# A change to a kernel

A Trainium2 kernel in raw Bass. Each change is traced through the code before it is run; then its result is given, and at the end why.

## The inputs

The reference program's inputs, by name, type and shape:

~~~text
x: float32 [4, 1024, 512]
ctx_1024: float32 [4, 1024, 512]
itok_BxS_8_8191: int32 [4, 1024]
itok_BxS2_1_8191: int32 [4, 1024]
mask_BxSxS2_if1: int32 [4, 1024, 1024]
g_xattn: float32 [1]
g_ffn: float32 [1]
L0_xattn_W_q: float32 [512, 512]
L0_xattn_W_k: float32 [512, 512]
L0_xattn_W_v: float32 [512, 512]
L0_xattn_W_o: float32 [512, 512]
L0_ffn_gamma_light: float32 [512]
L0_ffn_wq_light: float32 [512, 512]
L0_ffn_wkv_light: float32 [512, 1024]
L0_ffn_wo_light: float32 [512, 512]
L0_ffn_q_routing_token: float32 [512]
L0_ffn_kv_routing_token: float32 [512]
L0_ffn_gamma_heavy: float32 [512]
L0_ffn_wq_heavy: float32 [512, 512]
L0_ffn_wkv_heavy: float32 [1024, 512]
L0_ffn_wo_heavy: float32 [512, 512]
~~~

## The kernel

This version passes the check below. Parts that the changes do not touch are left out, as marked.

~~~python
from contextlib import ExitStack
import numpy as np
import concourse.bass as bass
from concourse import mybir
F32 = mybir.dt.float32
F16 = mybir.dt.float16
I32 = mybir.dt.int32
ALU = mybir.AluOpType
ACT = mybir.ActivationFunctionType
AX = mybir.AxisListType
P = 128
B, S, D = 4, 1024, 512
NT = S // P
KT = D // P
XH, XD = 16, D // 16
GH = P // XD
NG = XH // GH
FH, FD = 8, D // 8
HP = FH // 2
NQ = 512
LN_EPS = 1e-5
# ... lines 22 to 35 left out
    def sem(self, name):
        return self.ctx.enter_context(self.nc.semaphore(f"{self.phase}_{name}"))
def prime(eng, *sems):
    for sem in sems:
        eng.sem_inc(sem, 1)
def after(eng, sem, count):
    eng.wait_ge(sem, count + 1)
def alone(eng, passed):
    eng.sem_inc(passed, 1)
class Chain:
    def __init__(self, eng, sem, base=0):
        self.eng, self.sem, self.base, self.n = eng, sem, base, 0
    def mark(self, ins):
        ins.then_inc(self.sem, 1)
        self.n += 1
        return self.base + self.n
    def wait(self):
        self.eng.wait_ge(self.sem, self.base + self.n)
def prepare_weights(nc, t, keep):
    with ExitStack() as ctx:
        m = Memory(nc, ctx, "w")
        natural = m.sb("natural", [P, 6, KT, D])
        turned = m.sb("turned", [P, 6, KT, D])
# ... lines 59 to 76 left out
        def _(sp):
# ... lines 78 to 90 left out
            for i in range(3):
                for g in range(NG):
                    sp.dma_start(t["xattn_wt"][g, i], turned[:, i, :, g * P:(g + 1) * P]).then_inc(stored, 16)
            sp.dma_start(t["xattn_wo_t"], turned[:, 3]).then_inc(stored, 16)
            for hp in range(HP):
                half, at = hp // 2, (hp % 2) * 2 * P
                cols = turned[:, 4 + half, :, at:at + 2 * P].rearrange("p k (h s d) -> p k h s d", h=2, s=2)
                for s in range(2):
                    for h in range(2):
                        sp.dma_start(t["heavy_wt"][hp, 1 + s, :, :, h * FD:(h + 1) * FD],
                                     cols[:, :, h, s]).then_inc(stored, 16)
# ... lines 102 to 105 left out
            sp.wait_ge(stored, 16 * (3 * NG + 1 + HP * 4 + HP + 1))
        @block.gpsimd
        def _(pool):
            nc.gpsimd.memset(keep["ident"][:], 0.0).then_inc(ident_made, 1)
# ... lines 110 to 113 left out
            nc.gpsimd.memset(keep["minus_half"][:], -0.5).then_inc(consts_made, 1)
# ... lines 115 to 124 left out
        def _(act):
# ... lines 126 to 132 left out
            act.activation(keep["gates"][:], gate_in[:], ACT.Tanh).then_inc(gated, 1)
            for n in range(N_TURN):
# ... lines 135 to 137 left out
                if which >= 4:
                    act.activation(dst, tp[:, n % 2].rearrange("p o c -> p (o c)"), ACT.Copy,
                                   scale=gam[:, 1, kt:kt + 1]).then_inc(copied, 1)
# ... lines 141 to 143 left out
        def _(dve):
# ... lines 145 to 151 left out
            for o in range(KT):
                dve.tensor_scalar(natural[:, 0, o], natural[:, 0, o], q_scale[:, o:o + 1], None,
                                  ALU.mult).then_inc(scaled, 1)
            dve.wait_ge(small_loaded, 64)
            for k in range(KT):
                dve.tensor_scalar(wqh[:, k], wqh[:, k], gam[:, 1, k:k + 1], -float(FD) ** -0.5,
                                  ALU.mult, ALU.mult).then_inc(scaled, 1)
                for i in range(3):
                    dve.tensor_scalar(light_w[:, i, k], light_w[:, i, k], gam[:, 0, k:k + 1], None,
                                      ALU.mult).then_inc(scaled, 1)
        @block.tensor
        def _(pe):
# ... lines 164 to 166 left out
            for n in range(N_TURN):
# ... lines 168 to 170 left out
                for o in range(KT):
                    ins = pe.transpose(tp[:, n % 2, o], natural[:, which, o, kt * P:(kt + 1) * P], keep["ident"][:])
                ins.then_inc(transposed, 1)
def cross_attention(nc, t, keep, batches=B):
    with ExitStack() as ctx:
        m = Memory(nc, ctx, "x")
        ctx_t = m.sb("ctx_t", [P, KT, S])
        xn_t = m.sb("xn_t", [P, KT, S])
        dist = m.sb("dist", [P, NT, S])
        prob = m.sb("prob", [P, 3, S])
        prob_t = m.sb("prob_t", [P, 2, GH, NT, 2 * P])
        attn_t = m.sb("attn_t", [P, NG, S])
        w_qk = m.sb("w_qk", [P, 2, KT, P])
        w_v = m.sb("w_v", [P, KT, P])
        part = m.sb("part", [P, 2, S], F16)
        q_stack = m.sb("q_stack", [P, 2, GH, S], F16)
        k_stack = m.sb("k_stack", [P, 2, GH, S], F16)
# ... lines 188 to 193 left out
        den_t = m.sb("den_t", [P, 2 * P])
        stats = m.sb("stats", [P, NT, 6])
        mean_var = m.sb("mean_var", [P, NT, 2])
        small = m.sb("small", [P, 6, NT])
        route = m.sb("route", [P, 2, NT])
# ... lines 199 to 213 stand in the diff
        spare_ps = m.ps("spare_ps", [P, 512])
        x_in, c_in, mask_in, pos_in = m.sem("x_in"), m.sem("c_in"), m.sem("mask_in"), m.sem("pos_in")
        x_again, k_in, out_stored = m.sem("x_again"), m.sem("k_in"), m.sem("out_stored")
        q_in = [m.sem(f"q_in{c}") for c in range(2)]
        w_qk_in, w_v_in, w_o_in = m.sem("w_qk_in"), m.sem("w_v_in"), m.sem("w_o_in")
        dve_did, pool_did = m.sem("dve_did"), m.sem("pool_did")
        turned, turned_out = m.sem("turned"), m.sem("turned_out")
        qk_made, v_made = m.sem("qk_made"), m.sem("v_made")
        high_done, low_done, v_out = m.sem("high_done"), m.sem("low_done"), m.sem("v_out")
        scored, biased, exped = m.sem("scored"), m.sem("biased"), m.sem("exped")
        turn_a, turn_b, out_a, out_b = m.sem("turn_a"), m.sem("turn_b"), m.sem("out_a"), m.sem("out_b")
# ... lines 225 to 231 stand in the diff
        ALL = NG * STEPS
        PER_PAIR = 2 * GH
        GP = STEPS // PER_PAIR
# ... lines 235 to 245 stand in the diff
        ATTEND_AT = {1: (0, 3), 2: (3, 6), 5: (6, NT)}
        def window_of(n, stage):
            for w, at in enumerate(WINDOW_AT):
                first = n - stage
                if first >= 0 and first % PER_PAIR == at:
                    g, pair = divmod(first // PER_PAIR, GP)
                    kind = WINDOWS[2 * pair + w]
                    if kind and (kind[0] == "v" or g + 1 < NG):
# ... lines 254 to 258 left out
        def _(sp):
# ... lines 260 to 263 left out
            def stack_up(b, g, kind, c):
                after(sp, low_done, b * QK_PARTS + qk_part(g, kind, c) + 1)
                cols = slice(0, S) if kind == "k" else slice(c * 512, (c + 1) * 512)
                for r in range(4):
                    for j in range(GH):
                        which = r // 2 if kind == "k" else r % 2
                        stack = k_stack if kind == "k" else q_stack
                        sp.dma_start(stack[r * XD:(r + 1) * XD, g % 2, j, cols],
# ... lines 272 to 277 stand in the diff
                sp.dma_start(xs, t["x"][bass.ds(b, 1)].rearrange("a (t p) d -> p (a t) d", p=P)).then_inc(x_in, 16)
                sp.dma_start(kpos_i, t["itok_BxS2_1_8191"][bass.ds(b, 1)].to_broadcast([P, S])).then_inc(pos_in, 16)
                sp.dma_start(pos_i[:], t["itok_BxS_8_8191"][bass.ds(b, 1)].rearrange("a (t p) -> p (a t)", p=P),
                             allow_slow_non_contiguous=True).then_inc(pos_in, 16)
                sp.dma_start(mask, t["mask_BxSxS2_if1"][bass.ds(b, 1)].rearrange("a (t p) s -> p (a t) s", p=P)
# ... lines 283 to 286 left out
                for g in range(NG):
                    if g + 1 < NG:
                        sp.wait_ge(qk_made, b * QK_PARTS + 4 * g + 4)
                        load_qk(g + 1)
                        sp.wait_ge(v_made, b * V_PARTS + 2 * g + 2)
                        load_v(g + 1)
# ... lines 293 to 320 stand in the diff
                    cols = q % NT * GH
                    nc.gpsimd.tensor_scalar(den[:, q % 2], row_sum[:, cols:cols + GH], 1.0, 1.0,
                                            ALU.add, ALU.mult).then_inc(den_made, 1)
                    after(pool, den_turned, b * NG * NT + max(q - 1, 0))
                    pool.wait_ge(inverted, b * NG * NT + q + 1)
                    alone(pool, passed)
# ... lines 327 to 337 stand in the diff
                        act.wait_ge(turned, b * TURNS + first + i + 1)
                        act.activation(dst[:, :, i * P:(i + 1) * P], turn_ps[:, i % 2], ACT.Copy).then_inc(turned_out, 1)
                def high(g, kind, c, src):
                    act.wait_ge(qk_made, b * QK_PARTS + qk_part(g, kind, c) + 1)
                    if kind == "q" and c == 0:
                        act.wait_ge(k_in, (b * NG + g + 1) * 256)
                    elif kind == "k" and c == 0:
                        if g:
                            for h in range(2):
                                act.wait_ge(q_in[h], (b * NG + g) * 256)
                        else:
                            after(act, scored, b * ALL)
                    act.activation(part[:, 0, c * 512:(c + 1) * 512], src, ACT.Copy).then_inc(high_done, 1)
                def expo(n):
                    after(act, biased, b * ALL + n + 1)
                    s = n % STEPS
                    act.activation(prob[:, n % 3], prob[:, n % 3], ACT.Exp, scale=-1.0, bias=neg_max[:, s:s + 1],
                                   accum_out=row_sum[:, s:s + 1]).then_inc(exped, 1)
                def inverse_out(pair):
                    after(act, den_turned, b * NG * NT + 2 * pair + 2)
                    after(act, normed, b * PAIRS + pair)
                    act.activation(den_t[:], spare_ps[:, 0:2 * P], ACT.Copy).then_inc(den_out, 1)
                turn_out(0, ctx_t)
                turn_out(NT, xn_t)
# ... lines 362 to 367 stand in the diff
                        expo(n + 1)
                    if n % PER_PAIR == 0:
                        after(act, attended, b * PAIRS + max(pair - 1, 0))
                    act.wait_ge(turn_a, b * ALL + n + 1)
                    half = n // GH % 2
                    act.activation(prob_t[:, pair % 2, n % GH, 0:4, half * P:(half + 1) * P], turn_ps[:, 0],
                                   ACT.Copy).then_inc(out_a, 1)
# ... lines 375 to 377 left out
                    if w and w[1] == "v":
                        act.wait_ge(v_made, b * V_PARTS + 2 * w[0] + w[2] + 1)
                        after(act, attended, b * PAIRS + w[0] * GP)
                        act.activation(v_g[:, 4 * w[2]:4 * w[2] + 4], spare_ps[:].rearrange("p (i o) -> p i o", o=P),
                                       ACT.Copy).then_inc(v_out, 1)
# ... lines 383 to 407 stand in the diff
                    dve.tensor_tensor(part[:, 1, cols], src, part[:, 0, cols], ALU.subtract).then_inc(low_done, 1)
                def bias(n):
                    g, s = divmod(n, STEPS)
                    qt, j = divmod(s, GH)
                    after(dve, scored, b * ALL + n + 1)
                    if n >= 3:
                        dve.wait_ge(turn_b, b * ALL + n - 2)
                    alone(dve, passed)
                    dve.tensor_tensor_reduce(out=prob[:, n % 3], in0=dist[:, qt], in1=score_ps[:, n % 2],
                                             scale=keep["slopes"][:, g * GH + j:g * GH + j + 1], scalar=3.0e38,
                                             op0=ALU.add, op1=ALU.min,
                                             accum_out=neg_max[:, s:s + 1]).then_inc(biased, 1)
                def invert(q):
                    dve.wait_ge(den_made, b * NG * NT + q + 1)
                    after(dve, widened, b * NG * NT + max(q - 1, 0))
                    dve.reciprocal(inv[:, q % 2], den[:, q % 2]).then_inc(inverted, 1)
                def norm(pair):
                    g, at = divmod(pair, GP)
                    after(dve, attended, b * PAIRS + pair + 1)
                    after(dve, den_out, b * PAIRS + pair + 1)
# ... lines 428 to 434 stand in the diff
                dve.wait_ge(mask_in, (b + 1) * 16)
                for i in range(NT):
                    done.mark(dve.tensor_scalar(dist[:, i], mask[:, i], 0.0, MASKED, ALU.is_equal, ALU.mult))
                done.wait()
                for i in range(NT):
                    done.mark(dve.scalar_tensor_tensor(dist[:, i], kpos_neg, pos_f[:, i:i + 1], dist[:, i],
                                                       ALU.add, ALU.add))
# ... lines 442 to 449 stand in the diff
                        bias(n + 2)
                    if at == 0:
                        after(dve, attended, b * PAIRS + max(pair - 1, 0))
                    dve.wait_ge(turn_b, b * ALL + n + 1)
                    half = n // GH % 2
                    dve.tensor_copy(prob_t[:, pair % 2, n % GH, 4:8, half * P:(half + 1) * P], turn_ps[:, 1]
                                    ).then_inc(out_b, 1)
                    if n and n % GH == 0:
                        invert(n // GH - 1)
                    if at == 6 and pair:
                        norm(pair - 1)
                    w = window_of(n, 2)
                    if w and w[1] != "v":
# ... lines 463 to 504 stand in the diff
                    if k == KT - 1:
                        ins.then_inc(qk_made, 1)
                def fill(w, stage):
                    g, kind, c = w
                    if stage == 0:
                        if kind == "v":
                            after(pe, low_done, b * QK_PARTS + 4 * g + 4)
                            pe.wait_ge(w_v_in, (b * NG + g + 1) * 16)
                            if c:
                                pe.wait_ge(v_out, b * V_PARTS + 2 * g + 1)
                        else:
                            pe.wait_ge(v_out, b * V_PARTS + 2 * g)
                            after(pe, low_done, b * QK_PARTS + qk_part(g, kind, c))
                            pe.wait_ge(w_qk_in, (b * NG + g + 1) * 16)
                        after(pe, den_out, b * PAIRS + done_pairs[0])
# ... lines 520 to 530 left out
                def score(n):
                    g, s = divmod(n, STEPS)
# ... lines 533 to 535 left out
                    if s == 0:
                        pe.wait_ge(k_in, (b * NG + g + 1) * 256)
                        pe.wait_ge(q_in[0], (b * NG + g + 1) * 256)
                    if s == STEPS // 2:
                        pe.wait_ge(q_in[1], (b * NG + g + 1) * 256)
                    for c in range(2):
                        ins = pe.matmul(score_ps[:, n % 2, c * 512:(c + 1) * 512], q_stack[:, g % 2, j, qt * P:(qt + 1) * P],
                                        k_stack[:, g % 2, j, c * 512:(c + 1) * 512], start=True, stop=True)
                    ins.then_inc(scored, 1)
# ... lines 545 to 550 left out
                def attend(pair, first, last):
# ... lines 552 to 561 left out
                    if last == NT:
                        ins.then_inc(attended, 1)
# ... lines 564 to 567 left out
                pe.wait_ge(dve_did, b * DVE_BATCH + 3 * NT + 1)
                turn_rows(NT, xs)
                after(pe, turned_out, b * TURNS + 2 * NT)
                pe.wait_ge(w_qk_in, (b * NG + 1) * 16)
                after(pe, x1_made, b * NT)
                for n, (kind, c) in enumerate((("k", 0), ("k", 1), ("q", 0), ("q", 1))):
                    for k in range(KT):
                        project(0, kind, c, score_ps[:, n // 2, c * 512:(c + 1) * 512], k)
# ... lines 576 to 579 left out
                for n in range(ALL):
# ... lines 581 to 583 left out
                    for h, (sem, out) in enumerate(((turn_a, out_a), (turn_b, out_b))):
                        after(pe, out, b * ALL + n)
                        for k in range(4):
                            ins = pe.transpose(turn_ps[:, h, k], prob[:, n % 3, (4 * h + k) * P:(4 * h + k + 1) * P],
                                               keep["ident"][:])
# ... lines 589 to 600 left out
                    for stage in range(2):
                        w = window_of(n, stage)
                        if w:
                            fill(w, stage)
                attend(PAIRS - 1, 0, NT)
                turn_inverses(PAIRS - 1)
# ... lines 607 to 623 stand in the diff
        W = D // P
        w_qkv = m.sb("w_qkv", [P, 3, KT, D])
        w_o = m.sb("w_o", [P, KT, D])
        y_t = m.sb("y_t", [P, 2, KT, D])
        x1 = m.sb("x1", [P, 2, W, D])
        qk_t = m.sb("qk_t", [P, 2, 2, KT, D])
# ... lines 630 to 632 left out
        attn_t = m.sb("attn_t", [P, 2, HP, P])
# ... lines 634 to 636 left out
        score_ps = m.ps("score_ps", [P, 2, HP, P])
        turn_ps = m.ps("turn_ps", [P, 2, HP, P])
# ... lines 639 to 641 left out
        G = 2 * B
        s = keep["route_s"][:].rearrange("p w b t -> p (w b) t")
        log_k, minus_a, part_max, s_max = (m.sb(name, [P, G]) for name in ("log_k", "minus_a", "part_max", "s_max"))
        most, most_k, part_sum, log_sum = (m.sb(name, [P, G]) for name in ("most", "most_k", "part_sum", "log_sum"))
        x, e, score_f, rest = (m.sb(name, [P, G, NT]) for name in ("x", "e", "score_f", "rest"))
# ... lines 647 to 649 left out
        hit = m.sb("hit", [P, S])
# ... lines 651 to 653 left out
        CH = NT // 2
        rows = m.sb("rows", [P, 2, CH, D])
# ... lines 656 to 659 left out
        projected, proj_out = m.sem("projected"), m.sem("proj_out")
        scored, topped, shifted, exped = m.sem("scored"), m.sem("topped"), m.sem("shifted"), m.sem("exped")
        summed, inverted, scaled = m.sem("summed"), m.sem("inverted"), m.sem("scaled")
        turned, turned_out, attended, attn_out = m.sem("turned"), m.sem("turned_out"), m.sem("attended"), m.sem("attn_out")
        out_made, result = m.sem("out_made"), m.sem("result")
        dve_did, top_parts, top_all, stepped = m.sem("dve_did"), m.sem("top_parts"), m.sem("top_all"), m.sem("stepped")
# ... lines 666 to 671 left out
        passed = m.sem("passed")
# ... lines 673 to 675 left out
        ALL = 2 * W
# ... lines 677 to 679 left out
        RANKS = {1: 6, 2: 6, 3: 6, 4: 4, 5: 4, 6: 3, 7: 3}
# ... lines 681 to 688 left out
        def batches(eng, body):
# ... lines 690 to 695 left out
        def _(sp):
# ... lines 697 to 713 left out
            def body(b, last):
# ... lines 715 to 717 left out
                else:
# ... lines 719 to 721 left out
                    sp.dma_start(all_scores[:], t["scores"].unsqueeze(0).to_broadcast([P, B * NT, P])).then_inc(scores_in, 16)
                for half in range(2):
# ... lines 724 to 728 left out
                    sp.dma_start(t["mid"][bass.ds(b, 1), half * D:(half + 1) * D]
                                 .rearrange("a (t p) d -> p (a t) d", p=P), x1[:, half]).then_inc(stored[half], 16)
# ... lines 731 to 742 left out
        def _(pool):
            def scale(nw, w):
# ... lines 745 to 748 left out
            def scatter(b):
                pool.wait_ge(ranked, b + 1)
                for i in range(NT):
# ... lines 752 to 754 left out
                    nc.gpsimd.indirect_dma_start(
                        t["q_rows"], bass.IndirectOffsetOnAxis(keep["place"][:, b, i:i + 1], 0),
                        rows[:, c, i % CH], None, bounds_check=B * NQ - 1, oob_is_err=False).then_inc(scattered[c], 16)
# ... lines 758 to 764 left out
            nc.gpsimd.partition_all_reduce(s_max[:], part_max[:], P, bass.bass_isa.ReduceOp.max).then_inc(top_all, 1)
# ... lines 766 to 771 left out
        def _(act):
# ... lines 773 to 783 left out
            def expo(nw, w):
                after(act, shifted, nw + 1)
                act.activation(prob[:, w % 2], prob[:, w % 2], ACT.Exp, scale=float(FD) ** -0.5).then_inc(exped, 1)
            def body(b, last):
                for w in range(ALL):
# ... lines 789 to 806 left out
                    act.activation(prob_t[:, w % 2], turn_ps[:], ACT.Copy).then_inc(turned_out, 1)
# ... lines 808 to 812 left out
                    act.activation(attn_t[:, w % 2], attn_ps[:], ACT.Copy).then_inc(attn_out, 1)
# ... lines 814 to 824 left out
        def _(dve):
            prime(dve, result, shifted)
            def shift(nw, w):
                after(dve, scored, nw + 1)
                dve.reduce_max(top[:, w % 2], heads(score_ps[:]), AX.X).then_inc(topped, 1)
# ... lines 830 to 832 left out
                dve.tensor_tensor(heads(prob[:, w % 2]), heads(score_ps[:]),
                                  top[:, w % 2].unsqueeze(2).to_broadcast([P, FH, P]), ALU.subtract).then_inc(shifted, 1)
# ... lines 835 to 839 left out
            def clip(j):
# ... lines 841 to 845 left out
                step.wait()
# ... lines 847 to 852 left out
            def renew(j):
                dve.wait_ge(r_logged, j + 1)
                dve.wait_ge(stepped, (j + 1) * MARKS)
                dve.tensor_tensor(minus_a[:], log_sum[:], most_k[:], ALU.add).then_inc(renewed, 1)
            own = Chain(dve, dve_did)
            def final_scores():
                dve.wait_ge(renewed, ITERS - 1)
                own.mark(dve.tensor_tensor(x[:], s, wide(minus_a[:]), ALU.subtract))
                own.wait()
                dve.tensor_scalar(x[:], x[:], 0.0, None, ALU.min).then_inc(final_set, 1)
            def factors():
                dve.wait_ge(r_scored, 1)
                own.mark(dve.tensor_scalar(rest[:], score_f[:], -1.0, 1.0, ALU.mult, ALU.add))
                own.wait()
                own.mark(dve.tensor_tensor(keep["factor"][:].rearrange("p w b t -> p (w b) t"), score_f[:], rest[:], ALU.add))
                own.wait()
# ... lines 869 to 873 left out
            def rank_tile(n):
# ... lines 875 to 888 left out
                own.wait()
                if i == NT - 1:
                    own.mark(dve.reduce_sum(rank[:, b], counts[:, b * NT:(b + 1) * NT], AX.X))
                    own.wait()
                    own.mark(dve.tensor_scalar(far[:, b], rank[:, b], float(NQ), float(OUT_OF_RANGE), ALU.is_ge, ALU.mult))
                    own.wait()
                    own.mark(dve.scalar_tensor_tensor(far[:, b], rank[:, b], float(b * NQ), far[:, b], ALU.add, ALU.add))
                    own.wait()
                    dve.tensor_copy(keep["place"][:, b], far[:, b]).then_inc(ranked, 1)
            def body(b, last):
                for w in range(ALL):
# ... lines 900 to 919 left out
                    dve.scalar_tensor_tensor(x1[:, half, w % W], proj_ps[:, 1], keep["gates"][:, 1:2],
                                             x1[:, half, w % W], ALU.mult, ALU.add).then_inc(result, 1)
                    if last and w in RANKS:
                        dve.wait_ge(scores_in, 16)
                        first = sum(RANKS[u] for u in RANKS if u < w)
# ... lines 925 to 932 left out
            own.wait()
# ... lines 934 to 941 left out
        def _(pe):
            prime(pe, projected, scored, attended, turned)
            def project(n, half, i, dst):
# ... lines 945 to 950 left out
                ins.then_inc(projected, 1)
# ... lines 952 to 954 left out
            def score(n, nw, w):
# ... lines 956 to 964 left out
                ins.then_inc(scored, 1)
            def body(b, last):
                for w in range(ALL):
# ... lines 968 to 980 left out
                    elif w == 0:
                        pe.wait_ge(r_scored, 1)
                        pe.transpose(sum_ps[0:B * NT, P:2 * P], score_f[:, 0:B].rearrange("p b t -> p (b t)"),
                                     keep["ident"][:]).then_inc(r_turned, 1)
# ... lines 985 to 988 left out
                    ins.then_inc(turned, 1)
# ... lines 990 to 1000 left out
                    ins.then_inc(attended, 1)
# ... lines 1002 to 1024 left out
def heavy_attention(nc, t, keep):
    with ExitStack() as ctx:
        m = Memory(nc, ctx, "h")
        QT = NQ // P
# ... lines 1029 to 1035 left out
        q_stack = m.sb("q_stack", [P, 2, 2, NQ], F16)
        k_stack = m.sb("k_stack", [P, 2, 2, 2, S], F16)
# ... lines 1038 to 1041 left out
        attn_t = m.sb("attn_t", [P, HP, NQ])
# ... lines 1043 to 1048 left out
        score_ps = m.ps("score_ps", [P, 2, S])
        turn_ps = m.ps("turn_ps", [P, 2, 4, P])
# ... lines 1051 to 1057 left out
        scored, topped, exped = m.sem("scored"), m.sem("topped"), m.sem("exped")
        turn_a, turn_b, out_a, out_b = m.sem("turn_a"), m.sem("turn_b"), m.sem("out_a"), m.sem("out_b")
        inverted, widened, inv_turned, inv_out = (m.sem(n) for n in ("inverted", "widened", "inv_turned", "inv_out"))
        attended, normed, projected, proj_out = (m.sem(n) for n in ("attended", "normed", "projected", "proj_out"))
        passed = m.sem("passed")
        block = ctx.enter_context(nc.Block())
        STEPS = QT * 2
        ALL = HP * STEPS
# ... lines 1066 to 1077 left out
        def _(sp):
# ... lines 1079 to 1082 left out
            def stack_up(b, g):
                after(sp, low_done, b * PARTS + 3 * g + 1)
                for h in range(2):
                    rows = slice(h * FD, (h + 1) * FD)
# ... lines 1087 to 1090 left out
                for h in range(2):
                    rows = slice(h * FD, (h + 1) * FD)
# ... lines 1093 to 1096 left out
            with sp.Fori(0, B) as b:
# ... lines 1098 to 1100 left out
                sp.dma_start(y_t[:], t["yn_t"][bass.ds(b, 1)].rearrange("a p k s -> p (a k) s")).then_inc(y_in, 16)
# ... lines 1102 to 1115 left out
        def _(pool):
            prime(pool, widened)
            with pool.Fori(0, B * HP) as it:
# ... lines 1119 to 1121 left out
                nc.gpsimd.tensor_scalar(inv_wide[:], inv[:].unsqueeze(2).to_broadcast([P, QT * 2, FD]),
                                        1.0, 1.0, ALU.mult, ALU.mult).then_inc(widened, 1)
        @block.scalar
        def _(act):
            prime(act, exped, out_a, inv_out, proj_out)
            with act.Fori(0, B) as b:
# ... lines 1128 to 1134 left out
                def expo(n):
# ... lines 1136 to 1139 left out
                    act.activation(prob[:, n % 3], score_ps[:, n % 2], ACT.Exp, scale=-1.0, bias=neg_max[:, g % 2, s:s + 1],
                                   accum_out=row_sum[:, g % 2, s:s + 1]).then_inc(exped, 1)
# ... lines 1142 to 1145 left out
                for i in range(QT):
                    act.wait_ge(rows_turned, b * QT + i + 1)
                    act.activation(xq_t[:, :, i * P:(i + 1) * P], turn_ps[:, i % 2], ACT.Copy).then_inc(rows_turned_out, 1)
# ... lines 1149 to 1151 left out
                for n in range(ALL):
# ... lines 1153 to 1158 left out
                    act.activation(prob_t[:, g % 2, n % 2, 0:4, s // 2 * P:s // 2 * P + P], turn_ps[:, 0],
                                   ACT.Copy).then_inc(out_a, 1)
# ... lines 1161 to 1166 left out
                for i in range(QT):
                    act.wait_ge(projected, b * QT + i + 1)
                    act.activation(out_rows[:, i], score_ps[:, i % 2, 0:D], ACT.Copy).then_inc(proj_out, 1)
        @block.vector
        def _(dve):
            prime(dve, v_out, out_b, normed, low_done)
            with dve.Fori(0, B) as b:
                def low(g, n, src):
                    dve.wait_ge(high_done, b * PARTS + 3 * g + n + 1)
                    cols = slice(n * 512, (n + 1) * 512)
# ... lines 1177 to 1336 left out
def combine(nc, t, keep):
    with ExitStack() as ctx:
        m = Memory(nc, ctx, "c")
        mid = m.sb("mid", [P, B, NT, D])
# ... lines 1341 to 1388 left out
        keep = {
            "ident": m.sb("ident", [P, P]), "ones": m.sb("ones", [P, P]),
            "before": m.sb("before", [P, P]), "after": m.sb("after", [P, P]),
            "minus_half": m.sb("minus_half", [P, NT]), "slopes": m.sb("slopes", [P, XH]),
            "gates": m.sb("gates", [P, 2]), "route_s": m.sb("route_s", [P, 2, B, NT]),
            "factor": m.sb("factor", [P, 2, B, NT]), "q_gate": m.sb("q_gate", [P, B, NT]),
# ... lines 1395 to 1422 left out
~~~

## The check

Each version is built for the chip and then run in the instruction-level simulator with its race detector on. The run must end, and the outputs must be finite and agree with the reference within bounds. A version can fail by a data race, a semaphore race, a deadlock, NaN or inf, wrong values, a read of memory that it has not written, or a refusal by the build. The simulator fills memory that was never written with NaN and refuses most reads of bytes that still belong to an earlier tile. The race detector takes semaphore waits and drains, with what follows from them, as order. Queue order serves between TensorE's matmuls and transposes, except in the row-tile case below; on another engine it does not order a compute instruction's write after an earlier compute instruction's read, whatever the distance. It also counts as data races, when nothing orders them, two engines on one PSUM bank and 32-partition quadrant, reads included; two matmuls from different row tiles of one tiling mode into one bank and quadrant; and two Pool instructions in which different Q7 cores both read or both write the same 16 partitions, the cores being counted from each operand's start partition. A wait on an engine's compute instruction covers its earlier compute instructions. Most reads of SBUF or PSUM bytes last written under another tensor's name are refused, padding included.

## Change 1, to the kernel above

~~~diff
--- before.py
+++ after.py
@@ -199,15 +199,16 @@
         pos_i = m.sb("pos_i", [P, NT], I32)
         pos_f = m.sb("pos_f", [P, NT])
         flat = prob_t[:].rearrange("p a b c d -> p (a b c d)")
-        xs = flat[:, 0:NT * D].rearrange("p (t d) -> p t d", d=D)
-        cs = flat[:, NT * D:2 * NT * D].rearrange("p (t d) -> p t d", d=D)
-        rest = flat[:, 2 * NT * D:]
-        mask = rest.bitcast(I32).rearrange("p (t s) -> p t s", s=S)
-        junk = rest[:, 0:D]
-        tokens = rest[:, D:3 * D].rearrange("p (w d) -> p w d", d=D)
-        wo_t = rest[:, 3 * D:(3 + KT) * D].rearrange("p (k d) -> p k d", d=D)
+        x_rows, x1_rows, xs, cs = (flat[:, i * NT * D:(i + 1) * NT * D].rearrange("p (t d) -> p t d", d=D)
+                                   for i in range(4))
+        mask = dist[:].bitcast(I32)
         kpos_i = prob[:, 0].bitcast(I32)
         kpos_neg = prob[:, 1]
+        assert NG % 2 == 0
+        wo_t = q_stack[:, 0].rearrange("p j s -> p (j s)").bitcast(F32).rearrange("p (k d) -> p k d", d=D)
+        k_memory = k_stack[:, 0].rearrange("p j s -> p (j s)").bitcast(F32)
+        tokens = k_memory[:, 0:2 * D].rearrange("p (w d) -> p w d", d=D)
+        junk = k_memory[:, 2 * D:3 * D]
         score_ps = m.ps("score_ps", [P, 2, S])
         turn_ps = m.ps("turn_ps", [P, 2, KT, P])
         attn_ps = m.ps("attn_ps", [P, 512])
@@ -225,7 +226,9 @@
         den_made, inverted, widened = m.sem("den_made"), m.sem("inverted"), m.sem("widened")
         den_turned, den_out = m.sem("den_turned"), m.sem("den_out")
         attended, normed = m.sem("attended"), m.sem("normed")
-        projected, x1_made = m.sem("projected"), m.sem("x1_made")
+        projected, x1_made, end_did = m.sem("projected"), m.sem("x1_made"), m.sem("end_did")
+        var_set, var_out, square_set, square_out = (m.sem(n) for n in ("var_set", "var_out", "square_set", "square_out"))
+        rows_ready, settled = m.sem("rows_ready"), m.sem("settled")
         passed = m.sem("passed")
         block = ctx.enter_context(nc.Block())
         STEPS = NT * GH
@@ -235,11 +238,8 @@
         PAIRS = ALL // PER_PAIR
         QK_PARTS = NG * 4
         V_PARTS = NG * 2
-        LN_MARKS = 3 * NT + 1
-        TO_END = LN_MARKS + 2 + 2 * NT
-        TO_SQUARES = TO_END + LN_MARKS + NT + 1
-        DVE_BATCH = TO_SQUARES + 2 * NT + 1 + NT
-        POOL_BATCH = 3
+        DVE_BATCH = 3 * NT + 1 + 2 + 2 * NT
+        END_BATCH = 6 * NT + 1
         TURNS = 3 * NT
         WINDOWS = [("v", 0), ("v", 1), ("k", 0), ("k", 1), None, ("q", 0), ("q", 1), None]
         WINDOW_AT = (3, 6)
@@ -272,6 +272,7 @@
                                      part[j * XD:(j + 1) * XD, which, cols]
                                      ).then_inc(k_in if kind == "k" else q_in[c], 16)
             with sp.Fori(0, batches) as b:
+                after(sp, attended, b * PAIRS)
                 load_qk(0)
                 load_v(0)
                 sp.dma_start(cs, t["ctx_1024"][bass.ds(b, 1)].rearrange("a (t p) d -> p (a t) d", p=P)).then_inc(c_in, 16)
@@ -293,28 +294,24 @@
                         stack_up(b, g + 1, "k", 1)
                         stack_up(b, g + 1, "q", 0)
                         stack_up(b, g + 1, "q", 1)
-                after(sp, attended, (b + 1) * PAIRS)
-                sp.dma_start(xs, t["x"][bass.ds(b, 1)].rearrange("a (t p) d -> p (a t) d", p=P)).then_inc(x_again, 16)
+                after(sp, scored, (b + 1) * ALL - STEPS)
                 sp.dma_start(wo_t, t["xattn_wo_t"]).then_inc(w_o_in, 16)
                 for i, n in enumerate(("L0_ffn_q_routing_token", "L0_ffn_kv_routing_token")):
                     sp.dma_start(tokens[:, i], t[n].rearrange("(a n) -> a n", a=1).to_broadcast([P, D])
                                  ).then_inc(w_o_in, 16)
-                sp.wait_ge(dve_did, (b + 1) * DVE_BATCH)
-                sp.dma_start(t["x1"][bass.ds(b, 1)].rearrange("a (t p) d -> p (a t) d", p=P), cs).then_inc(out_stored, 16)
-                sp.dma_start(t["yn"][bass.ds(b, 1)].rearrange("a (t p) d -> p (a t) d", p=P), xs).then_inc(out_stored, 16)
-                after(sp, turned_out, (b + 1) * TURNS)
-                sp.dma_start(t["yn_t"][bass.ds(b, 1)].rearrange("a p k s -> p (a k) s"), xn_t[:]).then_inc(out_stored, 16)
-                sp.wait_ge(out_stored, (b + 1) * 48)
-                alone(sp, passed)
+                after(sp, attended, (b + 1) * PAIRS - 1)
+                sp.dma_start(x_rows, t["x"][bass.ds(b, 1)].rearrange("a (t p) d -> p (a t) d", p=P)).then_inc(x_again, 16)
         @block.gpsimd
         def _(pool):
             prime(pool, widened)
             with pool.Fori(0, batches) as b:
-                def power(slot, at):
-                    pool.wait_ge(dve_did, b * DVE_BATCH + at)
-                    nc.gpsimd.tensor_tensor(small[:, slot + 1], small[:, slot], keep["minus_half"][:], ALU.pow
-                                            ).then_inc(pool_did, 1)
-                power(0, 2 * NT + 1)
+                def power(slot, cols, out_sem):
+                    nc.gpsimd.tensor_tensor(small[:, slot + 1, cols], small[:, slot, cols], keep["minus_half"][:, cols],
+                                            ALU.pow).then_inc(out_sem, 1)
+                pool.wait_ge(dve_did, b * DVE_BATCH + 2 * NT + 1)
+                power(0, slice(0, NT), pool_did)
+                pool.wait_ge(out_stored, b * 48 + 16)
+                alone(pool, settled)
                 for q in range(NG * NT):
                     pool.wait_ge(exped, b * ALL + (q + 1) * GH)
                     alone(pool, passed)
@@ -327,11 +324,18 @@
                     nc.gpsimd.tensor_scalar(den_wide[:, q % 2],
                                             inv[:, q % 2].unsqueeze(2).to_broadcast([P, GH, XD]), 1.0, 1.0,
                                             ALU.mult, ALU.mult).then_inc(widened, 1)
-                power(2, TO_END + 2 * NT + 1)
-                power(4, TO_SQUARES)
+                for k in range(NT + 1):
+                    if k < NT:
+                        pool.wait_ge(var_set, b * NT + k + 1)
+                        power(2, slice(k, k + 1), var_out)
+                    if k:
+                        pool.wait_ge(square_set, b * NT + k)
+                        power(4, slice(k - 1, k), square_out)
+            pool.wait_ge(out_stored, batches * 48 + 16)
         @block.scalar
         def _(act):
             prime(act, turned_out, out_a, den_out)
+            act.dma_start(den_t[:], t["x"][0, 0:P, 0:2 * P]).then_inc(out_stored, 16)
             with act.Fori(0, batches) as b:
                 def turn_out(first, dst):
                     for i in range(NT):
@@ -362,6 +366,7 @@
                 for n, (kind, c) in enumerate((("k", 0), ("k", 1), ("q", 0), ("q", 1))):
                     high(0, kind, c, score_ps[:, n // 2, c * 512:(c + 1) * 512])
                 expo(0)
+                act.wait_ge(settled, b + 1)
                 for n in range(ALL):
                     pair = n // PER_PAIR
                     if n + 1 < ALL:
@@ -383,25 +388,18 @@
                     elif w:
                         high(*w, spare_ps[:])
                 inverse_out(PAIRS - 1)
-                turn_out(2 * NT, xn_t)
+                turn_out(2 * NT, attn_t)
+                after(act, turned_out, (b + 1) * TURNS)
+                act.dma_start(t["yn_t"][bass.ds(b, 1)].rearrange("a p k s -> p (a k) s"), attn_t[:]).then_inc(out_stored, 16)
+                act.wait_ge(rows_ready, (b + 1) * NT)
+                act.dma_start(t["yn"][bass.ds(b, 1)].rearrange("a (t p) d -> p (a t) d", p=P), x_rows).then_inc(out_stored, 16)
+                after(act, x1_made, (b + 1) * NT)
+                act.dma_start(t["x1"][bass.ds(b, 1)].rearrange("a (t p) d -> p (a t) d", p=P), x1_rows).then_inc(out_stored, 16)
         @block.vector
         def _(dve):
             prime(dve, normed, biased, x1_made, out_b, low_done)
             with dve.Fori(0, batches) as b:
                 done = Chain(dve, dve_did, b * DVE_BATCH)
-                def layer_norm(rows, slot):
-                    for i in range(NT):
-                        done.mark(dve.bn_stats(stats[:, i], rows[:, i]))
-                    done.wait()
-                    alone(dve, passed)
-                    for i in range(NT):
-                        done.mark(dve.bn_aggr(mean_var[:, i], stats[:, i]))
-                    done.wait()
-                    done.mark(dve.tensor_scalar(small[:, slot], mean_var[:, :, 1], LN_EPS, None, ALU.add))
-                    dve.wait_ge(pool_did, b * POOL_BATCH + slot // 2 + 1)
-                    for i in range(NT):
-                        done.mark(dve.tensor_scalar(xs[:, i], rows[:, i], mean_var[:, i, 0:1],
-                                                    small[:, slot + 1, i:i + 1], ALU.subtract, ALU.mult))
                 def low(g, kind, c, src):
                     dve.wait_ge(high_done, b * QK_PARTS + qk_part(g, kind, c) + 1)
                     cols = slice(c * 512, (c + 1) * 512)
@@ -428,7 +426,18 @@
                     dve.tensor_tensor(attn_t[:, g, at * 2 * P:(at + 1) * 2 * P], attn_ps[:, 0:2 * P], den_t[:],
                                       ALU.mult).then_inc(normed, 1)
                 dve.wait_ge(x_in, (b + 1) * 16)
-                layer_norm(xs, 0)
+                for i in range(NT):
+                    done.mark(dve.bn_stats(stats[:, i], xs[:, i]))
+                done.wait()
+                alone(dve, passed)
+                for i in range(NT):
+                    done.mark(dve.bn_aggr(mean_var[:, i], stats[:, i]))
+                done.wait()
+                done.mark(dve.tensor_scalar(small[:, 0], mean_var[:, :, 1], LN_EPS, None, ALU.add))
+                dve.wait_ge(pool_did, b + 1)
+                for i in range(NT):
+                    done.mark(dve.tensor_scalar(xs[:, i], xs[:, i], mean_var[:, i, 0:1], small[:, 1, i:i + 1],
+                                                ALU.subtract, ALU.mult))
                 dve.wait_ge(pos_in, (b + 1) * 32)
                 done.mark(dve.tensor_scalar(kpos_neg, kpos_i, -1.0, None, ALU.mult))
                 done.mark(dve.tensor_copy(pos_f[:], pos_i[:]))
@@ -442,8 +451,10 @@
                 for n, (kind, c) in enumerate((("k", 0), ("k", 1), ("q", 0), ("q", 1))):
                     low(0, kind, c, score_ps[:, n // 2, c * 512:(c + 1) * 512])
                 done.wait()
+                assert done.n == DVE_BATCH
                 bias(0)
                 bias(1)
+                dve.wait_ge(settled, b + 1)
                 for n in range(ALL):
                     pair, at = divmod(n, PER_PAIR)
                     if n + 2 < ALL:
@@ -463,42 +474,64 @@
                         low(*w, spare_ps[:])
                 invert(NG * NT - 1)
                 norm(PAIRS - 1)
+                end = Chain(dve, end_did, b * END_BATCH)
                 dve.wait_ge(x_again, (b + 1) * 16)
-                for i in range(NT):
-                    dve.wait_ge(projected, b * NT + i + 1)
-                    dve.scalar_tensor_tensor(cs[:, i], score_ps[:, i % 2, 0:D], keep["gates"][:, 0:1], xs[:, i],
-                                             ALU.mult, ALU.add).then_inc(x1_made, 1)
-                after(dve, x1_made, (b + 1) * NT)
-                layer_norm(cs, 2)
-                done.wait()
-                for i in range(NT):
-                    done.mark(dve.tensor_tensor_reduce(out=junk, in0=xs[:, i], in1=xs[:, i], scale=1.0, scalar=0.0,
-                                                       op0=ALU.mult, op1=ALU.add, accum_out=mean_var[:, i, 0:1]))
-                    done.wait()
-                done.mark(dve.tensor_scalar(small[:, 4], mean_var[:, :, 0], 1e-24, 1.0 / D, ALU.max, ALU.mult))
                 dve.wait_ge(w_o_in, (b + 1) * 48)
-                for w in range(2):
-                    for i in range(NT):
-                        done.mark(dve.tensor_tensor_reduce(out=junk, in0=xs[:, i], in1=tokens[:, w], scale=1.0,
-                                                           scalar=0.0, op0=ALU.mult, op1=ALU.add,
-                                                           accum_out=route[:, w, i:i + 1]))
-                        done.wait()
-                done.mark(dve.tensor_copy(keep["route_s"][:, :, bass.ds(b, 1), :], route[:].unsqueeze(2)))
-                dve.wait_ge(pool_did, (b + 1) * POOL_BATCH)
-                for i in range(NT):
-                    done.mark(dve.tensor_scalar(xs[:, i], xs[:, i], small[:, 5, i:i + 1], None, ALU.mult))
-                assert done.n == DVE_BATCH
+                for k in range(NT + 2):
+                    new, mid, old = (i if 0 <= i < NT else None for i in (k, k - 1, k - 2))
+                    if new is not None:
+                        dve.wait_ge(projected, b * NT + new + 1)
+                        dve.scalar_tensor_tensor(x1_rows[:, new], score_ps[:, new % 2, 0:D], keep["gates"][:, 0:1],
+                                                 x_rows[:, new], ALU.mult, ALU.add).then_inc(x1_made, 1)
+                    if mid is not None:
+                        dve.wait_ge(var_out, b * NT + mid + 1)
+                        end.mark(dve.tensor_scalar(x_rows[:, mid], x1_rows[:, mid], mean_var[:, mid, 0:1],
+                                                   small[:, 3, mid:mid + 1], ALU.subtract, ALU.mult))
+                    if new is not None:
+                        after(dve, x1_made, b * NT + new + 1)
+                        end.mark(dve.bn_stats(stats[:, new], x1_rows[:, new]))
+                    if mid is not None or new is not None:
+                        end.wait()
+                        alone(dve, passed)
+                    if new is not None:
+                        end.mark(dve.bn_aggr(mean_var[:, new], stats[:, new]))
+                    if mid is not None:
+                        end.mark(dve.tensor_tensor_reduce(out=junk, in0=x_rows[:, mid], in1=x_rows[:, mid], scale=1.0,
+                                                          scalar=0.0, op0=ALU.mult, op1=ALU.add,
+                                                          accum_out=small[:, 0, mid:mid + 1]))
+                    end.wait()
+                    if new is not None:
+                        dve.tensor_scalar(small[:, 2, new:new + 1], mean_var[:, new, 1:2], LN_EPS, None, ALU.add
+                                          ).then_inc(var_set, 1)
+                    if mid is not None:
+                        dve.tensor_scalar(small[:, 4, mid:mid + 1], small[:, 0, mid:mid + 1], 1e-24, 1.0 / D,
+                                          ALU.max, ALU.mult).then_inc(square_set, 1)
+                    if old is not None:
+                        for w in range(2):
+                            end.wait()
+                            alone(dve, passed)
+                            end.mark(dve.tensor_tensor_reduce(out=junk, in0=x_rows[:, old], in1=tokens[:, w], scale=1.0,
+                                                              scalar=0.0, op0=ALU.mult, op1=ALU.add,
+                                                              accum_out=route[:, w, old:old + 1]))
+                        dve.wait_ge(square_out, b * NT + old + 1)
+                        dve.tensor_scalar(x_rows[:, old], x_rows[:, old], small[:, 5, old:old + 1], None, ALU.mult
+                                          ).then_inc(rows_ready, 1)
+                end.wait()
+                end.mark(dve.tensor_copy(keep["route_s"][:, :, bass.ds(b, 1), :], route[:].unsqueeze(2)))
+                assert end.n == END_BATCH
         @block.tensor
         def _(pe):
             prime(pe, scored, attended, den_turned)
             with pe.Fori(0, batches) as b:
+                def turn_row(first, rows, i):
+                    if i >= 2:
+                        after(pe, turned_out, b * TURNS + first + i - 1)
+                    for k in range(KT):
+                        ins = pe.transpose(turn_ps[:, i % 2, k], rows[:, i, k * P:(k + 1) * P], keep["ident"][:])
+                    ins.then_inc(turned, 1)
                 def turn_rows(first, rows):
                     for i in range(NT):
-                        if i >= 2:
-                            after(pe, turned_out, b * TURNS + first + i - 1)
-                        for k in range(KT):
-                            ins = pe.transpose(turn_ps[:, i % 2, k], rows[:, i, k * P:(k + 1) * P], keep["ident"][:])
-                        ins.then_inc(turned, 1)
+                        turn_row(first, rows, i)
                 def project(g, kind, c, out, k):
                     w, src = (1, ctx_t) if kind == "k" else (0, xn_t)
                     ins = pe.matmul(out, w_qk[:, w, k], src[:, k, c * 512:(c + 1) * 512], start=k == 0, stop=k == KT - 1)
@@ -607,17 +640,20 @@
                 after(pe, normed, (b + 1) * PAIRS)
                 after(pe, biased, (b + 1) * ALL)
                 pe.wait_ge(w_o_in, (b + 1) * 48)
-                for i in range(NT):
-                    if i >= 2:
-                        after(pe, x1_made, b * NT + i - 1)
-                    for k in range(KT):
-                        ins = pe.matmul(score_ps[:, i % 2, 0:D], attn_t[:, k, i * P:(i + 1) * P], wo_t[:, k],
-                                        start=k == 0, stop=k == KT - 1)
-                    ins.then_inc(projected, 1)
-                pe.wait_ge(dve_did, (b + 1) * DVE_BATCH)
-                after(pe, out_a, (b + 1) * ALL)
-                after(pe, out_b, (b + 1) * ALL)
-                turn_rows(2 * NT, xs)
+                for i in range(NT + 3):
+                    if i == 3:
+                        after(pe, out_a, (b + 1) * ALL)
+                        after(pe, out_b, (b + 1) * ALL)
+                    if i < NT:
+                        if i >= 2:
+                            after(pe, x1_made, b * NT + i - 1)
+                        for k in range(KT):
+                            ins = pe.matmul(score_ps[:, i % 2, 0:D], attn_t[:, k, i * P:(i + 1) * P], wo_t[:, k],
+                                            start=k == 0, stop=k == KT - 1)
+                        ins.then_inc(projected, 1)
+                    if i >= 3:
+                        pe.wait_ge(rows_ready, b * NT + i - 2)
+                        turn_row(2 * NT, x_rows, i - 3)
 def light_attention_and_route(nc, t, keep):
     with ExitStack() as ctx:
         m = Memory(nc, ctx, "l")
~~~

### Trace

1. Hunks in order.
   - Views: `x_rows, x1_rows, xs, cs` are quarters of `prob_t`. `mask` moves to `dist`, `wo_t` to `q_stack[:, 0]`, and `tokens` and `junk` to `k_stack[:, 0]`.
   - Semaphores: `end_did`, `var_set`, `var_out`, `square_set`, `square_out`, `rows_ready`, `settled`.
   - Constants: `DVE_BATCH`, `END_BATCH`; `POOL_BATCH` goes.
   - SP: an `attended` wait at the batch start, earlier tail loads, stores removed.
   - Pool: `power` takes columns, `settled` is raised, and a per-tile tail is added.
   - ACT: a priming DMA into `den_t`, a `settled` wait, the last turn into `attn_t`, three stores.
   - DVE: `layer_norm` is inlined at the head, and the tail becomes a three-stage pipeline over k.
   - PE: `turn_row`; final projections interleave with transposes.

2. Sizes. GH = 4, NT = 8, NG = 4, so `prob_t` holds 2·4·8·256 = 16384 floats, exactly 4·NT·D. `x_rows` and `x1_rows` fill `prob_t[:, 0]`; `xs` and `cs` fill `prob_t[:, 1]`. `q_stack[:, 0]` is 4096 fp16 = 2048 fp32 = KT·D. `tokens` plus `junk` need 1536 of the 2048 fp32 in `k_stack[:, 0]`. `dist` is NT·S words, as `mask` needs. All views stay under the tensor's own name, so the other-name refusal does not arise.

3. Do early loads hit live data? ALL = 128 and PAIRS = 16. `x_rows` is loaded after `after(sp, attended, (b + 1) * PAIRS - 1)`, when pair 14, the last user of half 0, is done; pair 15 uses half 1. `wo_t` and the tokens wait for `(b + 1) * ALL - STEPS` scores, so groups 0 to 2 are finished, and group 3 reads slot 1. The next batch's `xs`, `cs`, `mask` and `kpos_i` follow `attended` at b·16. Attending pair 15 needs its probabilities evacuated, hence exponentiated and biased, so `dist` and `prob` are free. Closed by `after(sp, attended, b * PAIRS)`.

4. Can the next batch overwrite data being stored? Stores read `x_rows`, `x1_rows` and `attn_t`. `out_stored` is 16 from the priming DMA and gains 48 per batch; Pool waits for `b * 48 + 16`, the full total of all issued DMAs, which meets the Trainium skill's DMA page warning about partial counts on a shared semaphore. ACT and DVE wait for `settled` before the n loop, where `prob_t` and `attn_t` are written. The priming DMA's write to `den_t` is likewise finished before `inverse_out`. Closed by `act.wait_ge(settled, b + 1)` and its DVE twin.

5. Reuse of `q_stack[:, 0]` and `k_stack[:, 0]`: the next `stack_up` waits for `low_done` of the new batch, a DVE instruction after the whole old tail. That in turn follows new-batch `qk_made`, a PE instruction after the old projections. `junk`, `tokens` and `wo_t` are therefore released.

6. PE tail. At i = 0, 1, 2 only projections issue; at i = 3 `out_a` and `out_b` are waited, then projection 3, then `rows_ready >= b*8 + 1` and the turn of row 0. At i = 10 row 7 turns with `rows_ready` at 8. ACT overwrites column block r of `attn_t` after `turned` for row r; projection r, the only reader of that block in the tail, was issued earlier on PE and is covered. Is there a cycle? DVE raises row 0 ready at k = 2, which needs projection 2, which needs `x1_made` for tile 0 from k = 0. At i = 3 PE issues projection 3 before waiting for row 0. No cycle.

7. Pool tail. At k = 0 it serves `var_set` 1. At k = 1 it serves `var_set` 2 and then `square_set` 1; at k = 8 only `square_set` 8. DVE raises variance k + 1 and then square k in trip k, and asks for both results in trip k + 1, so the order agrees. `small[:, 0, mid]` is written by the reduce, then `end.wait()`, then read into `small[:, 4]`. No deadlock or unordered producer here.

8. Counts. The head marks 8 + 8 + 1 + 8 for the norm, 2 for positions and 16 for `dist`, 43 = 3·8 + 1 + 2 + 16. The tail marks stats 8, normalise 8, aggregate 8, squares 8, routes 16 and one copy: 49 = `END_BATCH`. Both asserts hold.

9. DVE tail by hand, k = 2 (new 2, mid 1, old 0). `x1_rows[:, 2]` is made. `x_rows[:, 1]` is overwritten; its reader, the x1 instruction of trip 1, was covered by `after(dve, x1_made, b * NT + new + 1)` in that trip. Statistics follow, then `end.wait()`, then aggregate and square reduce, then `end.wait()` again.
   The variance and square preparations issue next, and then the old stage:
   - w = 0: `end.wait()`, reduce reading `x_rows[:, 0]` and writing `junk`.
   - w = 1: `end.wait()`, covering w = 0, then a second reduce with `in0=x_rows[:, old]`.
   - `dve.wait_ge(square_out, b * NT + old + 1)`, value b·8 + 1.
   - `dve.tensor_scalar(x_rows[:, old], x_rows[:, old], ...)`, which writes `x_rows[:, 0]`.

10. Question: is that last write ordered after the w = 1 read? The wait inside the w loop stands before each reduce, so none follows w = 1. Could `square_out` carry the order? Its first increment in the batch comes from Pool after `square_set >= b*8 + 1`. That is incremented by the DVE instruction of trip 1 for mid = 0, a whole trip before the w = 1 reduce of trip 2. Pool therefore knows nothing of this reduce. The mark on `end_did` from w = 1 is first waited in trip 3, after the write has been issued. The check says queue order outside TensorE does not order a write after an earlier read. The Trainium skill's VectorE page also warns that the DRAIN between operations is not a data-visibility fence. The pair is unordered.

11. Do other trips escape? At k = 5, old = 3 has the same sequence. At k = 9, new and mid are None; the unconditional `end.wait()` comes before the w loop, and the closing `end.wait()` only after the in-place write. All eight tiles have the gap. The removed block had `done.wait()` after every route reduce, then a copy, then the in-place scaling, so the earlier order depended on a wait that is now on the other side of the instruction.

12. Other DVE reuse. For k up to 7, `junk` from w = 1 is next written by the square reduce of trip k + 1, after its middle `end.wait()`; for k = 8, by the w = 0 reduce of trip 9, after `end.wait()`. `route` is read by the final copy after `end.wait()`, and its next-batch writes follow many later DVE waits. `mean_var` reads by the variance instruction are covered through `var_out`. These close.

13. Weighing. Bounds, counts, storage reuse and progress hold on the printed lines. The in-place scaling of `x_rows[:, old]` against the w = 1 route reduce has no wait on any schedule, first met at k = 2 of batch 0. It is a write after read on one queue, which the detector counts as unordered. The values would probably be right in the simulator, so the forecast is a data race report rather than wrong numbers.

Verdict before the run: it fails with a data race (chance of passing: 8 in 100).

### Result

The version passed the check.

## Why change 1 passed

A near version read memory that it had not written, or went out of bounds:

~~~text
RuntimeError: Attempt to read data for sbuf tensor x_attn_t (id: 29) accessed memory that's potentially conflicting with
  - l_counts (line 33, 
~~~

From that version to this one:

~~~diff
--- before.py
+++ after.py
@@ -332,4 +332,5 @@
                         pool.wait_ge(square_set, b * NT + k)
                         power(4, slice(k - 1, k), square_out)
+            pool.wait_ge(out_stored, batches * 48 + 16)
         @block.scalar
         def _(act):
~~~

The riskiest place is the end of the last batch. ACT issues the stores of `attn_t`, `x_rows` and `x1_rows` and does not wait for them. Inside the loop `pool.wait_ge(out_stored, b * 48 + 16)` covers only the earlier batches' stores, and the removed `sp.wait_ge(out_stored, (b + 1) * 48)` no longer closes the last one. `pool.wait_ge(out_stored, batches * 48 + 16)` does: with four batches it waits for 208, the priming DMA's 16 plus 4 · 48, before Pool leaves the section.

The near version lacks only that line. Its message says the read of `x_attn_t` met memory conflicting with `l_counts`, a tensor of the next section. The pending reader is the `yn_t` store: among the printed DMAs that raise `out_stored`, it alone has `attn_t[:]` as its source, and a wait on that semaphore cures the fault. The deciding rules are the check's refusal of bytes that belong to another tensor and the Trainium skill's DMA page: only the full increment shows completion.

One point stays open. No printed wait separates the `w = 1` route reduce from the in-place scaling of `x_rows[:, old]`. By the check's stated rule that pair looked unordered, yet the run reported nothing. The printed code does not explain this, and the pass settles nothing about the chip.

The trace in hindsight. Step 10 decided the forecast and the run did not bear it out. It took the absence of a wait between the `w = 1` reduce and `dve.tensor_scalar(x_rows[:, old], x_rows[:, old], ...)` as an almost certain report. It also leaned on the VectorE page's DRAIN warning, which concerns a read after a write; this pair is a write after a read. Step 13 then called the race present on every schedule, too strong for that support.

Step 4 checked reuse only from one batch to the next, and step 7 stopped at the tail's `var_set` and `square_set` order. Neither visited `pool.wait_ge(out_stored, batches * 48 + 16)`, and step 1 left it out of its list of Pool changes. Step 2 was too broad in ruling out the other-name refusal because the views keep their tensor's name: the near version has the same views and was refused over `l_counts`. Asking who waits for batch 3's three stores, once SP's wait is removed, would have shown before the run that this line is the sole printed guard of the section's end. The suspected race in step 10 is still in the passing version's lines.

To carry over. When a change moves a loop's completion wait for its stores from the end of the trip to the start of the next one, check that a wait after the loop covers the last trip before the section's memory is reused under other names.
